# A change to a kernel

A Trainium2 kernel in Tile for eight cores. Each change is traced through the code before it is run; then its result is given, and at the end why.

## The inputs

From the reference program:

~~~python
kernel_name = 'mk_decoder_preln_d1_seqx_r4_195fe3'
~~~

The reference program's inputs, by name, type and shape, before any split over the cores:

~~~text
x: bfloat16 [16, 128, 1024]
ctx_4096: bfloat16 [16, 128, 1024]
L0_attn_Wq: bfloat16 [1024, 1024]
L0_attn_Wk: bfloat16 [1024, 256]
L0_attn_Wv: bfloat16 [1024, 256]
L0_attn_Wo: bfloat16 [1024, 1024]
L0_ffn_W_res: bfloat16 [16, 1024]
L0_ffn_W_pre: bfloat16 [4, 1024]
L0_ffn_W_post: bfloat16 [4, 1024]
L0_ffn_H_res_base: bfloat16 [4, 4]
L0_ffn_H_pre_base: bfloat16 [4]
L0_ffn_H_post_base: bfloat16 [4]
L0_ffn_gate: bfloat16 [1]
L0_ffn_W_branch: bfloat16 [256, 256]
~~~

## The kernel

This version passes the check below. Lines that stand in the diff are not repeated here, as marked.

~~~python
import numpy as np
import ml_dtypes
from concourse import mybir
from concourse import replica_groups as rg
F32 = mybir.dt.float32
BF = mybir.dt.bfloat16
ALU = mybir.AluOpType
# ... lines 8 to 14 stand in the diff
    return {"x": s, "ctx_4096": s}
def _consts():
    n = 128
    t = np.arange(n)
    I = np.eye(n)
    def fwd(freqs, even):
        m = np.zeros((n, n))
        ang = 2 * np.pi * np.outer(t, freqs) / n
        m[:, :64] = np.cos(ang)
        m[:, 64:] = -np.sin(ang)
        if even:
            m[:, 64] = (-1.0) ** t
        return m
    fe = np.arange(64)
    fo = np.arange(64) + 0.5
    Fe, Fo = fwd(fe, True), fwd(fo, False)
    sw = np.concatenate([np.arange(64, 128), np.arange(64)])
    def inv(freqs, even, conj_first, scale):
        g1 = np.zeros((n, n))
        g2 = np.zeros((n, n))
        ang = 2 * np.pi * np.outer(freqs, t) / n
        c, s = np.cos(ang) * 2 / n, np.sin(ang) * 2 / n
        g1[:64], g1[64:] = c, c
        sgn = 1.0 if conj_first else -1.0
        g2[:64], g2[64:] = sgn * s, -sgn * s
        if even:
            g1[0] = 1.0 / n
            g1[64] = (-1.0) ** t / n
            g2[0] = 0
            g2[64] = 0
        return g1 * scale, g2 * scale
    G1, G2 = inv(fe, True, True, 1.0)
    Ge1, Ge2 = inv(fe, True, False, 0.5)
    Go1, Go2 = inv(fo, False, False, 0.5)
    D = I.copy()
    D[127, :] -= 1.0
    sel = np.zeros((n, n))
    sel[127, :] = 1.0
    R = np.zeros((n, n))
    for b in range(4):
        for d in range(16):
            R[b * 32 + d + 16, b * 32 + d] = -1.0
            R[b * 32 + d, b * 32 + d + 16] = 1.0
    invf = 1.0 / (500000.0 ** (np.arange(0, 32, 2) / 32.0))
    ang = np.outer(np.tile(invf, 8), t)
    cos, sin = np.cos(ang), np.sin(ang)
    mN = np.where(t[None, :] > t[:, None], NEG, 0.0)
    mT = mN.T
    first = dict(ident=I, R=R, cos=cos, sin=sin, D=D, Fe=Fe, Fesw=Fe[:, sw], Fo=Fo, Fosw=Fo[:, sw])
    second = dict(mN=mN, mT=mT, G1=G1, G2=G2, Ge1=Ge1, Ge2=Ge2, Go1=Go1, Go2=Go2, sel=sel)
    return first, second
def kernel(tc, ins, outs):
    nc = tc.nc
    V, S, T, G = nc.vector, nc.scalar, nc.tensor, nc.gpsimd
    out = outs[0]
    first, second = _consts()
    pools = []
    def bfarr(d):
        return np.concatenate([d[k] for k in d], axis=1).astype(ml_dtypes.bfloat16)
    import contextlib
# ... lines 75 to 84 stand in the diff
        def mm(o, l, r, start, stop, **kw):
            T.matmul(o, l, r, start=start, stop=stop, skip_group_check=True, **kw)
        S.preload_act_table_set("natural_log_exp_and_others")
        eps = cp.tile([128, 2], F32, name="eps")
        V.memset(eps[:, 0:1], 1e-5)
        V.memset(eps[:, 1:2], 1.1920929e-07)
        wz = cp.tile([128, 512], BF, name="wz")
        V.memset(wz[:], 1.0)
        x = cp.tile([128, 2, 1024], BF, name="x")
        for b in range(2):
            nc.sync.dma_start(x[:, b], ins["x"][b])
        cst1 = cp.tile([128, 128 * len(first)], BF, name="cst1")
        c1 = nc.inline_tensor(bfarr(first), name="cst_first")
        G.dma_start(cst1[:], c1[:, :])
        cst2 = cp.tile([128, 128 * len(second)], BF, name="cst2")
        c2 = nc.inline_tensor(bfarr(second), name="cst_second")
        C = {}
        for i, k in enumerate(first):
            C[k] = cst1[:, i * 128 : (i + 1) * 128]
        for i, k in enumerate(second):
            C[k] = cst2[:, i * 128 : (i + 1) * 128]
        ident = C["ident"]
        wkk = cp.tile([128, 8, 256], BF, name="wkk")
        nc.sync.dma_start(wkk[:], ins["L0_attn_Wk"][:, :].rearrange("(a p) n -> p a n", p=128))
        wqv = ins["L0_attn_Wq"][:, :].rearrange("(a p) n -> p a n", p=128)
        wqs = []
        for a in range(4):
            wq = wqp.tile([128, 2, 1024], BF, name="wq")
            nc.sync.dma_start(wq[:], wqv[:, 2 * a : 2 * a + 2])
            wqs.append(wq)
        wv = cp.tile([128, 8, 256], BF, name="wv")
        nc.sync.dma_start(wv[:], ins["L0_attn_Wv"][:, :].rearrange("(a p) n -> p a n", p=128))
        nc.sync.dma_start(cst2[:], c2[:, :])
        ctx = cp.tile([128, 2, 1024], BF, name="ctx")
        for b in range(2):
            nc.sync.dma_start(ctx[:, b], ins["ctx_4096"][b])
        wo = big.tile([128, 8, 1024], BF, name="wo", offset=0)
        wov = ins["L0_attn_Wo"][:, :].rearrange("(a p) n -> p a n", p=128)
        for a in range(2):
            nc.sync.dma_start(wo[:, 4 * a : 4 * a + 4], wov[:, 4 * a : 4 * a + 4])
        wb = cp.tile([128, 2, 256], BF, name="wb")
        nc.sync.dma_start(wb[:], ins["L0_ffn_W_branch"][:, :].rearrange("(a p) n -> p a n", p=128))
        wc = cp.tile([24, 1024], BF, name="wc")
        nc.sync.dma_start(wc[0:16], ins["L0_ffn_W_res"][:, :])
        nc.sync.dma_start(wc[16:20], ins["L0_ffn_W_pre"][:, :])
        nc.sync.dma_start(wc[20:24], ins["L0_ffn_W_post"][:, :])
        base = cp.tile([128, 25], BF, name="base")
        nc.sync.dma_start(base[:, 0:16], ins["L0_ffn_H_res_base"][:, :].flatten().partition_broadcast(128))
        nc.sync.dma_start(base[:, 16:20], ins["L0_ffn_H_pre_base"][:].partition_broadcast(128))
        nc.sync.dma_start(base[:, 20:24], ins["L0_ffn_H_post_base"][:].partition_broadcast(128))
        nc.sync.dma_start(base[:, 24:25], ins["L0_ffn_gate"][:].partition_broadcast(128))
        wq2 = big.tile([128, 8, 2, 4, 128], BF, name="wq2", offset=16384)
        vO = cp.tile([128, 2, 8, 40], BF, name="vO")
        G.memset(vO[:], 1.0)
        warm = pb()
        for _ in range(12):
            mm(warm[:], wz[:, 0:128], wz[:], True, True)
        def ln_stats(src, tag):
            st = wk.tile([128, 2, 6], F32, name="st")
            for h in range(2):
                V.bn_stats(st[:, h], src[:, 512 * h : 512 * h + 512])
            mv = wk.tile([128, 2], F32, name="mv")
            V.bn_aggr(mv[:], st[:])
            lv = wk.tile([128, 1], F32, name="lv")
            S.activation(lv[:], mv[:, 1:2], AF.Ln, bias=eps[:, 0:1])
            rs = wk.tile([128, 1], F32, name="rs" + tag)
            S.activation(rs[:], lv[:], AF.Exp, scale=-0.5)
            nmr = wk.tile([128, 1], F32, name="nmr" + tag)
            V.scalar_tensor_tensor(nmr[:], mv[:, 0:1], -1.0, rs[:], ALU.mult, ALU.mult)
            return mv, rs, nmr
        xT = cp.tile([128, 8, 2, 128], BF, name="xT")
        for b in range(2):
            mv, rs, nmr = ln_stats(x[:, b], "1")
            xh = wk.tile([128, 1024], BF, name="xh", tag="s1")
            V.tensor_scalar(xh[:], x[:, b], rs[:], nmr[:], ALU.mult, ALU.add)
            pt = pb(BF)
            for k in range(8):
                T.transpose(pt[:, 128 * k : 128 * k + 128], xh[:, 128 * k : 128 * k + 128], ident)
            S.copy(xT[:, :, b], pt[:].rearrange("p (k t) -> p k t", k=8))
        for a in range(4):
            for i in range(2):
                for h in range(2):
                    V.tensor_copy(wq2[:, 2 * a + i, h].rearrange("p j (r d) -> p j r d", r=4), wqs[a][:, i, 512 * h : 512 * h + 512].rearrange("p (r j d) -> p j r d", r=4, j=4))
# ... lines 168 to 363 stand in the diff
            S.activation(s3[:, 2:3], s3[:, 1:2], AF.Exp, scale=-0.5)
# ... lines 365 to 411 stand in the diff
            V.tensor_tensor(rri[:], P4[:, 3, 1:4], PI4[:, 3, 0:3], op=ALU.mult)
            kr = wk.tile([128, 4, 4], F32, name="kr")
            kc = wk.tile([128, 4, 4], F32, name="kc")
            V.memset(kr[:], 0.0)
            V.memset(kc[:], 0.0)
            V.tensor_tensor(kr[:, :, 1:4], rr[:], rri[:].unsqueeze(1).to_broadcast([128, 4, 3]), op=ALU.mult)
            PT4 = P[:].rearrange("p (i j) -> p j i", i=4)
            PIT4 = PI[:].rearrange("p (i j) -> p j i", i=4)
            cc = wk.tile([128, 4, 3], F32, name="cc")
            V.tensor_tensor(cc[:], PT4[:, :, 0:3], PIT4[:, :, 1:4], op=ALU.mult)
            cci = wk.tile([128, 3], F32, name="cci")
            V.tensor_tensor(cci[:], PT4[:, 3, 1:4], PIT4[:, 3, 0:3], op=ALU.mult)
            V.tensor_tensor(kc[:, :, 1:4], cc[:], cci[:].unsqueeze(1).to_broadcast([128, 4, 3]), op=ALU.mult)
            vr = wk.tile([128, 4, 4], F32, name="vr")
            V.tensor_copy(vr[:], P4[:, 3].unsqueeze(1).to_broadcast([128, 4, 4]))
# ... lines 427 to 450 stand in the diff
            V.tensor_tensor_scan(s1[:].rearrange("p i j -> p (i j)"), kr[:].rearrange("p i j -> p (i j)"), vr[:].rearrange("p i j -> p (i j)"), initial=0.0, op0=ALU.mult, op1=ALU.add)
            ur = wk.tile([128, 4, 4], F32, name="ur")
            V.reciprocal(ur[:], s1[:, :, 3].unsqueeze(1).to_broadcast([128, 4, 4]))
            s2 = wk.tile([128, 4, 4], F32, name="s2")
# ... lines 455 to 461 stand in the diff
            ur = Hs[b, "u"]
            uv = wk.tile([128, 8], F32, name="uv")
            V.tensor_tensor(uv[:, 0:4], ur[:, 0], ab[:, 0:4], op=ALU.mult)
            V.tensor_tensor(uv[:, 4:8], vr[:, 0], ab[:, 4:8], op=ALU.mult)
            H = wk.tile([128, 4, 4], F32, name="H")
            V.tensor_tensor(H[:], P[:].rearrange("p (i j) -> p i j", i=4), uv[:, 0:4].unsqueeze(2).to_broadcast([128, 4, 4]), op=ALU.mult)
            H2 = wk.tile([128, 4, 4], F32, name="H2")
            V.tensor_tensor(H2[:], H[:], uv[:, 4:8].unsqueeze(1).to_broadcast([128, 4, 4]), op=ALU.mult)
            H3 = wk.tile([128, 16], BF, name="H3")
# ... lines 471 to 477 stand in the diff
                for i in (2 * h, 2 * h + 1):
                    cs = slice(256 * (i % 2), 256 * (i % 2) + 256)
                    dg = w4.tile([128, 4, 128], BF, name="dg")
                    V.tensor_tensor(dg[:], ident.unsqueeze(1).to_broadcast([128, 4, 128]), H3[:, 4 * i : 4 * i + 4].unsqueeze(2).to_broadcast([128, 4, 128]), op=ALU.mult)
# ... lines 482 to 505 stand in the diff
            for arm in tc.SwitchCoreId([mybir.EngineType.Pool, mybir.EngineType.SP], n=128):
                rank = arm.logical % 8
                dst = rg.logical_to_physical_core_id(arm.logical - rank, arm.node_id_4)
                peer = rg.CoreAddress.from_physical(dst)
                mask = rg.get_dma_mask_from_physical(arm.pa.phys, dst)
                for k, (b, h) in enumerate(pieces):
                    sl = slice(512 * h, 512 * h + 512)
                    cc.remote_dma(every[:, rank, b, sl], mine[b, h][:], remote_sem=cc.sems[k], pid=peer.pnc, routing_id=peer.rid, dma_engine_mask=mask)
                    if rank == 0:
                        n = sum(bin(rg.get_dma_mask_from_physical(rg.logical_to_physical_core_id(arm.logical + r, arm.node_id_4), dst)).count("1") for r in range(8))
                        cc.wait_inc(cc.sems[k], n, acquire=[every[:, :, b, sl]])
                        nc.sync.dma_start(orr[b][:, :, sl], every[:, :, b, sl])
~~~

## The check

Each version is built for the chip and then run in the instruction-level simulator with its race detector on. The run must end, and the outputs must be finite and agree with the reference within bounds. A version can fail by a data race, a semaphore race, a deadlock, NaN or inf, wrong values, a read of memory that it has not written, or a refusal by the build. The simulator fills memory that was never written with NaN and refuses most reads of bytes that still belong to an earlier tile. Tile gives a tile its slot at its first write; tiles of one tag take their slots in the order in which the code first writes them, while other ready work may be reordered; a deadlock over slots is found when the kernel is built. The race detector takes semaphore waits and drains, with what follows from them, as order. Queue order serves between TensorE's matmuls and transposes, except in the row-tile case below; on another engine it does not order a compute instruction's write after an earlier compute instruction's read, whatever the distance. It also counts as data races, when nothing orders them, two engines on one PSUM bank and 32-partition quadrant, reads included; two matmuls from different row tiles of one tiling mode into one bank and quadrant; and two Pool instructions in which different Q7 cores both read or both write the same 16 partitions, the cores being counted from each operand's start partition. A wait on an engine's compute instruction covers its earlier compute instructions. Most reads of SBUF or PSUM bytes last written under another tensor's name are refused, padding included.

## Change 1, to the kernel above

~~~diff
--- before.py
+++ after.py
@@ -8,7 +8,8 @@
 AF = mybir.ActivationFunctionType
 X = mybir.AxisListType.X
 NEG = -1.0e9
-LAG = 8
+ATT = ((10500, 15000), (19500, 24000))
+CTX = ((11000, 14500), (22000, 25000))
 CORES = [list(range(8))]
 def input_shard_spec():
     s = (("core_a", "core_b", "hbm"), None, None)
@@ -75,10 +76,12 @@
     with contextlib.ExitStack() as es:
         cp = es.enter_context(tc.sbuf_pool(name="cp", bufs=1))
         wk = es.enter_context(tc.sbuf_pool(name="wk", bufs=2))
+        w8 = es.enter_context(tc.sbuf_pool(name="w8", bufs=8))
         w4 = es.enter_context(tc.sbuf_pool(name="w4", bufs=4))
         big = es.enter_context(tc.sbuf_pool(name="big", bufs=1))
         wqp = es.enter_context(tc.sbuf_pool(name="wqp", bufs=4))
-        psB = es.enter_context(tc.psum_pool(name="psB", bufs=8))
+        psB = es.enter_context(tc.psum_pool(name="psB", bufs=6))
+        psX = es.enter_context(tc.psum_pool(name="psX", bufs=2))
         def pb(dt=F32):
             w = 512 if dt == F32 else 1024
             return psB.tile([128, w], dt, name="pb")
@@ -168,196 +171,261 @@
         cosb = C["cos"].unsqueeze(1).to_broadcast([128, 4, 128])
         sinb = C["sin"].unsqueeze(1).to_broadcast([128, 4, 128])
         qT = cp.tile([128, 8, 256], BF, name="qT")
+        kT = cp.tile([128, 2, 256], BF, name="kT")
         def rope(pq, dst):
-            qr = wk.tile([128, 512], BF, name="qr")
+            qr = w4.tile([128, 512], BF, name="qr")
             S.copy(qr[:], pq[:])
+            yield 700
             q3 = qr[:].rearrange("p (m t) -> p m t", t=128)
-            qc = wk.tile([128, 512], BF, name="qc")
-            qs = wk.tile([128, 512], BF, name="qs")
+            qc = w4.tile([128, 512], BF, name="qc")
+            qs = w4.tile([128, 512], BF, name="qs")
             V.tensor_tensor(qc[:].rearrange("p (m t) -> p m t", t=128), q3, cosb, op=ALU.mult)
             V.tensor_tensor(qs[:].rearrange("p (m t) -> p m t", t=128), q3, sinb, op=ALU.mult)
+            yield 900
             pr = pb()
             mm(pr[:], ident, qc[:], True, False)
             mm(pr[:], C["R"], qs[:], False, True)
-            dst(pr)
-        kT = cp.tile([128, 2, 256], BF, name="kT")
-        pk = pb()
-        for hf in range(2):
-            for a in range(8):
-                mm(pk[:, 256 * hf : 256 * hf + 256], wkk[:, a, 128 * hf : 128 * hf + 128], xT[:, a].rearrange("p b t -> p (b t)"), a == 0, a == 7)
-        def dk(pr):
-            S.copy(kT[:], pr[:].rearrange("p (h t) -> p h t", h=2))
-        rope(pk, dk)
-        for m2 in range(4):
+            yield 650
+            S.copy(dst, pr[:].rearrange("p (m t) -> p m t", m=2))
+        def t_k():
+            pk = pb()
+            for hf in range(2):
+                for a in range(8):
+                    mm(pk[:, 256 * hf : 256 * hf + 256], wkk[:, a, 128 * hf : 128 * hf + 128], xT[:, a].rearrange("p b t -> p (b t)"), a == 0, a == 7)
+            yield 2300
+            yield from rope(pk, kT[:])
+        def t_q(m2):
             pq = pb()
             for mi in range(2):
                 m = 2 * m2 + mi
                 for a in range(8):
                     mm(pq[:, 256 * mi : 256 * mi + 256], wq2[:, a, m // 4, m % 4], xT[:, a].rearrange("p b t -> p (b t)"), a == 0, a == 7)
-            def dq(pr, m2=m2):
-                S.copy(qT[:, 2 * m2 : 2 * m2 + 2], pr[:].rearrange("p (m t) -> p m t", m=2))
-            rope(pq, dq)
-        for b in range(2):
-            pv = pb()
-            for a in range(8):
-                mm(pv[:, 0:256], xT[:, a, b], wv[:, a], a == 0, a == 7)
-            S.copy(vO[:, b, :, 0:32], pv[:, 0:256].rearrange("p (g d) -> p g d", g=8))
+            yield 2300
+            yield from rope(pq, qT[:, 2 * m2 : 2 * m2 + 2])
+        def t_v():
+            for b in range(2):
+                pv = pb()
+                for a in range(8):
+                    mm(pv[:, 0:256], xT[:, a, b], wv[:, a], a == 0, a == 7)
+                yield 1200
+                S.copy(vO[:, b, :, 0:32], pv[:, 0:256].rearrange("p (g d) -> p g d", g=8))
         wcT = cp.tile([128, 8, 24], BF, name="wcT")
-        pw = pb(BF)
-        for k in range(8):
-            T.transpose(pw[:, 24 * k : 24 * k + 24], wc[0:24, 128 * k : 128 * k + 128], ident[0:24, 0:24])
-        V.tensor_copy(wcT[:], pw[:, 0:192].rearrange("p (k n) -> p k n", k=8))
         g1 = cp.tile([128, 4], F32, name="g1")
-        V.tensor_scalar(g1[:, 0:1], base[:, 24:25], -80.0, None, ALU.max)
-        S.activation(g1[:, 1:2], g1[:, 0:1], AF.Exp, scale=-1.0)
-        V.tensor_scalar(g1[:, 2:3], g1[:, 1:2], 1.0, None, ALU.add)
-        V.reciprocal(g1[:, 3:4], g1[:, 2:3])
         gi = cp.tile([128, 16], F32, name="gi")
-        G.memset(gi[:], 0.0)
         omg = cp.tile([128, 1], F32, name="omg")
-        V.tensor_scalar(omg[:], g1[:, 3:4], -1.0, 1.0, ALU.mult, ALU.add)
-        for i in range(4):
-            V.tensor_copy(gi[:, 5 * i : 5 * i + 1], omg[:])
+        def t_wc():
+            pw = pb(BF)
+            for k in range(8):
+                T.transpose(pw[:, 24 * k : 24 * k + 24], wc[0:24, 128 * k : 128 * k + 128], ident[0:24, 0:24])
+            V.tensor_copy(wcT[:], pw[:, 0:192].rearrange("p (k n) -> p k n", k=8))
+            V.tensor_scalar(g1[:, 0:1], base[:, 24:25], -80.0, None, ALU.max)
+            S.activation(g1[:, 1:2], g1[:, 0:1], AF.Exp, scale=-1.0)
+            V.tensor_scalar(g1[:, 2:3], g1[:, 1:2], 1.0, None, ALU.add)
+            V.reciprocal(g1[:, 3:4], g1[:, 2:3])
+            G.memset(gi[:], 0.0)
+            V.tensor_scalar(omg[:], g1[:, 3:4], -1.0, 1.0, ALU.mult, ALU.add)
+            for i in range(4):
+                V.tensor_copy(gi[:, 5 * i : 5 * i + 1], omg[:])
+            yield 500
         SC = 1.0 / np.sqrt(32.0)
         x1s, Hs = {}, {}
         mN = C["mN"].unsqueeze(1).to_broadcast([128, 4, 128])
         mT = C["mT"].unsqueeze(1).to_broadcast([128, 4, 128])
-        def attention(b):
+        cxT = {}
+        def t_att(b, hf):
             bs = slice(128 * b, 128 * b + 128)
-            cx = wk.tile([128, 1024], BF, name="cx")
-            ctxT = wk.tile([128, 8, 128], BF, name="ctxT")
-            for hf in range(2):
-                negm = wk.tile([128, 4, 4], BF, name="negm")
-                pn = [pb() for r in range(4)]
-                for r in range(4):
-                    mm(pn[r][:].rearrange("p (j k) -> p j k", j=4), ident, mN, True, False)
-                for j in range(4):
-                    for r in range(4):
-                        rs = slice(32 * r, 32 * r + 32)
-                        mm(pn[r][:, 128 * j : 128 * j + 128], qT[rs, 4 * hf + j, bs], kT[rs, hf, bs], False, j == 3, tile_position=(32 * r, 0))
-                for r in range(4):
-                    V.tensor_reduce(negm[:, r], pn[r][:].rearrange("p (j k) -> p j k", j=4), axis=X, op=ALU.max, negate=True)
-                pt = [pb() for r in range(4)]
-                for r in range(4):
-                    mm(pt[r][:].rearrange("p (j q) -> p j q", j=4), ident, mT, True, False)
-                    for j in range(4):
-                        mm(pt[r][:, 128 * j : 128 * j + 128], negm[:, r, j : j + 1].to_broadcast([128, 128]), ident, False, False)
+            if hf == 0:
+                cxT[b] = wk.tile([128, 8, 128], BF, name="ctxT")
+            ctxT = cxT[b]
+            cx = w4.tile([128, 512], BF, name="cx")
+            negm = w4.tile([128, 4, 4], BF, name="negm")
+            pn = [pb() for r in range(4)]
+            for r in range(4):
+                mm(pn[r][:].rearrange("p (j k) -> p j k", j=4), ident, mN, True, False)
+            for j in range(4):
                 for r in range(4):
                     rs = slice(32 * r, 32 * r + 32)
-                    mm(pt[r][:].rearrange("p (j q) -> p j q", j=4), kT[rs, hf, bs], qT[rs, 4 * hf : 4 * hf + 4, bs], False, True, tile_position=(32 * r, 0))
-                for rp in range(2):
-                    pc = pb()
-                    for ri in range(2):
-                        r = 2 * rp + ri
-                        PT = w4.tile([128, 512], BF, name="PT")
-                        S.activation(PT[:], pt[r][:], AF.Exp, scale=SC)
-                        for j in range(4):
-                            o = 33 * (4 * ri + j)
-                            mm(pc[:, o : o + 33], PT[:, 128 * j : 128 * j + 128], vO[:, b, 4 * hf + r, 0:33], True, True)
-                    pc3 = pc[:, 0:264].rearrange("p (e d) -> p e d", e=8)
-                    r8 = wk.tile([128, 8], F32, name="r8")
-                    V.reciprocal(r8[:], pc3[:, :, 32])
-                    c0 = 512 * hf + 256 * rp
-                    V.tensor_tensor(cx[:, c0 : c0 + 256].rearrange("p (e d) -> p e d", e=8), pc3[:, :, 0:32], r8[:].unsqueeze(2).to_broadcast([128, 8, 32]), op=ALU.mult)
-                tp = pb(BF)
-                for k in range(4):
-                    T.transpose(tp[:, 128 * k : 128 * k + 128], cx[:, 512 * hf + 128 * k : 512 * hf + 128 * k + 128], ident)
-                S.copy(ctxT[:, 4 * hf : 4 * hf + 4].rearrange("p a q -> p (a q)"), tp[:, 0:512])
+                    mm(pn[r][:, 128 * j : 128 * j + 128], qT[rs, 4 * hf + j, bs], kT[rs, hf, bs], False, j == 3, tile_position=(32 * r, 0))
+            yield 1700
+            for r in range(4):
+                V.tensor_reduce(negm[:, r], pn[r][:].rearrange("p (j k) -> p j k", j=4), axis=X, op=ALU.max, negate=True)
+            yield 700
+            pt = []
+            for r in range(4):
+                p = pb()
+                pt.append(p)
+                mm(p[:].rearrange("p (j q) -> p j q", j=4), ident, mT, True, False)
+                for j in range(4):
+                    mm(p[:, 128 * j : 128 * j + 128], negm[:, r, j : j + 1].to_broadcast([128, 128]), ident, False, False)
+                yield 600
+            for r in range(4):
+                rs = slice(32 * r, 32 * r + 32)
+                mm(pt[r][:].rearrange("p (j q) -> p j q", j=4), kT[rs, hf, bs], qT[rs, 4 * hf : 4 * hf + 4, bs], False, True, tile_position=(32 * r, 0))
+            yield 550
+            for rp in range(2):
+                PTs = []
+                for ri in range(2):
+                    PT = w8.tile([128, 512], BF, name="PT")
+                    S.activation(PT[:], pt[2 * rp + ri][:], AF.Exp, scale=SC)
+                    PTs.append(PT)
+                    yield 500
+                pc = pb()
+                for ri in range(2):
+                    r = 2 * rp + ri
+                    for j in range(4):
+                        o = 33 * (4 * ri + j)
+                        mm(pc[:, o : o + 33], PTs[ri][:, 128 * j : 128 * j + 128], vO[:, b, 4 * hf + r, 0:33], True, True)
+                yield 400
+                pc3 = pc[:, 0:264].rearrange("p (e d) -> p e d", e=8)
+                r8 = w4.tile([128, 8], F32, name="r8")
+                V.reciprocal(r8[:], pc3[:, :, 32])
+                c0 = 256 * rp
+                V.tensor_tensor(cx[:, c0 : c0 + 256].rearrange("p (e d) -> p e d", e=8), pc3[:, :, 0:32], r8[:].unsqueeze(2).to_broadcast([128, 8, 32]), op=ALU.mult)
+            yield 700
+            tp = pb(BF)
+            for k in range(4):
+                T.transpose(tp[:, 128 * k : 128 * k + 128], cx[:, 128 * k : 128 * k + 128], ident)
+            yield 400
+            S.copy(ctxT[:, 4 * hf : 4 * hf + 4].rearrange("p a q -> p (a q)"), tp[:, 0:512])
+            yield 650
+        def t_wo(b):
+            ctxT = cxT[b]
             x1 = wk.tile([128, 1024], BF, name="x1")
+            pxs = []
             for h in range(2):
                 sl = slice(512 * h, 512 * h + 512)
-                px = pb()
+                px = psX.tile([128, 512], F32, name="px")
+                pxs.append(px)
                 for m in range(8):
                     mm(px[:], ctxT[:, m], wo[:, m, sl], m == 0, m == 7)
+                    if m == 3:
+                        yield 1000
+                yield 1200
                 V.tensor_tensor(x1[:, sl], px[:], x[:, b, sl], op=ALU.add)
+            yield 700
             mv, rs, nmr = ln_stats(x1, "2")
+            yield 2200
             x2h = wk.tile([128, 1024], BF, name="x2h")
             V.tensor_scalar(x2h[:], x1[:], rs[:], nmr[:], ALU.mult, ALU.add)
             x1s[b] = (x1, x2h)
+            yield 600
         Vs = {}
         for nm in ("Fe", "Fesw", "Fo", "Fosw"):
-            Vs[nm] = cp.tile([128, 2, 1024], BF, name="V" + nm)
-        def ctxspec(b):
-            vp = wk.tile([128, 1024], BF, name="vp")
-            for h in range(2):
-                sl = slice(512 * h, 512 * h + 512)
+            for b in range(2):
+                for h in range(2):
+                    Vs[nm, b, h] = cp.tile([128, 512], BF, name="V%s%d%d" % (nm, b, h))
+        def t_ctx(b, h):
+            sl = slice(512 * h, 512 * h + 512)
+            vp = wk.tile([128, 512], BF, name="vp")
+            p = pb()
+            mm(p[:], C["D"], ctx[:, b, sl], True, True)
+            yield 500
+            S.copy(vp[:], p[:])
+            yield 700
+            for i, nm in enumerate(("Fe", "Fesw", "Fo", "Fosw")):
                 p = pb()
-                mm(p[:], C["D"], ctx[:, b, sl], True, True)
-                S.copy(vp[:, sl], p[:])
-            for i, nm in enumerate(Vs):
-                for h in range(2):
-                    sl = slice(512 * h, 512 * h + 512)
-                    p = pb()
-                    mm(p[:], C[nm], vp[:, sl], True, True)
-                    if (2 * i + h) % 3:
-                        S.copy(Vs[nm][:, b, sl], p[:])
-                    else:
-                        V.tensor_copy(Vs[nm][:, b, sl], p[:])
-        def xattn(b):
+                mm(p[:], C[nm], vp[:], True, True)
+                yield 400
+                if i % 2:
+                    S.copy(Vs[nm, b, h][:], p[:])
+                else:
+                    V.tensor_copy(Vs[nm, b, h][:], p[:])
+                yield 300
+        def t_xat(b, h):
             x1, x2h = x1s[b]
-            WT = wk.tile([128, 1024], BF, name="WT")
-            for h in range(2):
-                sl = slice(512 * h, 512 * h + 512)
-                A = wk.tile([128, 512], BF, name="A")
-                Bp = wk.tile([128, 512], BF, name="Bp")
+            sl = slice(512 * h, 512 * h + 512)
+            A = w4.tile([128, 512], BF, name="A")
+            Bp = w4.tile([128, 512], BF, name="Bp")
+            p = pb()
+            mm(p[:], C["Fe"], x2h[:, sl], True, True)
+            yield 450
+            qf = w4.tile([128, 512], BF, name="qf")
+            S.copy(qf[:], p[:])
+            yield 650
+            V.tensor_tensor(A[:], qf[:], Vs["Fe", b, h][:], op=ALU.mult)
+            V.tensor_tensor(Bp[:], qf[:], Vs["Fesw", b, h][:], op=ALU.mult)
+            yield 800
+            p = pb()
+            for c in range(4):
+                cs = slice(128 * c, 128 * c + 128)
+                mm(p[:, cs], A[:, cs], C["G1"], True, False)
+                mm(p[:, cs], Bp[:, cs], C["G2"], False, True)
+            yield 750
+            co = w4.tile([128, 4, 128], F32, name="co")
+            S.copy(co[:].rearrange("p c l -> p (c l)"), p[:])
+            yield 620
+            T9 = w4.tile([128, 4, 9], F32, name="T9")
+            R = w4.tile([128, 4, 128], F32, name="R")
+            for c in range(4):
+                V.max(T9[:, c, 0:8], co[:, c])
+            yield 850
+            for c in range(4):
+                V.match_replace(R[:, c], T9[:, c, 0:8], co[:, c], -3.0e38)
+            yield 850
+            V.tensor_reduce(T9[:, :, 8], R[:], axis=X, op=ALU.max)
+            yield 730
+            d9 = w4.tile([128, 4, 9], F32, name="d9")
+            V.tensor_tensor(d9[:], T9[:], T9[:, :, 0:1].to_broadcast([128, 4, 9]), op=ALU.subtract)
+            yield 230
+            e9 = w4.tile([128, 4, 9], F32, name="e9")
+            S.activation(e9[:], d9[:], AF.Exp)
+            yield 260
+            s9 = w4.tile([128, 4], F32, name="s9")
+            V.tensor_reduce(s9[:], e9[:], axis=X, op=ALU.add)
+            yield 230
+            l9 = w4.tile([128, 4], F32, name="l9")
+            S.activation(l9[:], s9[:], AF.Ln)
+            yield 240
+            nb = w4.tile([128, 4], F32, name="nb")
+            V.scalar_tensor_tensor(nb[:], T9[:, :, 0], -1.0, l9[:], ALU.mult, ALU.subtract)
+            yield 200
+            Ws = []
+            for c in range(4):
+                E = w8.tile([128, 128], BF, name="E")
+                S.activation(E[:], co[:, c], AF.Exp, bias=nb[:, c : c + 1])
+                yield 300
+                W = w8.tile([128, 128], BF, name="W")
+                V.scalar_tensor_tensor(W[:], co[:, c], T9[:, c, 8:9], E[:], ALU.is_ge, ALU.mult)
+                Ws.append(W)
+            yield 500
+            pt = pb(BF)
+            for c in range(4):
+                T.transpose(pt[:, 128 * c : 128 * c + 128], Ws[c][:], ident)
+            yield 400
+            WT = w4.tile([128, 512], BF, name="WT")
+            S.copy(WT[:], pt[:, 0:512])
+            yield 650
+            px = psX.tile([128, 512], F32, name="px")
+            mm(px[:], C["sel"], ctx[:, b, sl], True, False)
+            ps = []
+            for f in ("e", "o"):
                 p = pb()
-                mm(p[:], C["Fe"], x2h[:, sl], True, True)
-                qf = wk.tile([128, 512], BF, name="qf")
-                S.copy(qf[:], p[:])
-                V.tensor_tensor(A[:], qf[:], Vs["Fe"][:, b, sl], op=ALU.mult)
-                V.tensor_tensor(Bp[:], qf[:], Vs["Fesw"][:, b, sl], op=ALU.mult)
-                p = pb()
-                for c in range(4):
-                    cs = slice(128 * c, 128 * c + 128)
-                    mm(p[:, cs], A[:, cs], C["G1"], True, False)
-                    mm(p[:, cs], Bp[:, cs], C["G2"], False, True)
-                co = wk.tile([128, 4, 128], F32, name="co")
-                S.copy(co[:].rearrange("p c l -> p (c l)"), p[:])
-                T9 = wk.tile([128, 4, 9], F32, name="T9")
-                R = wk.tile([128, 4, 128], F32, name="R")
-                for c in range(4):
-                    V.max(T9[:, c, 0:8], co[:, c])
-                    V.match_replace(R[:, c], T9[:, c, 0:8], co[:, c], -3.0e38)
-                V.tensor_reduce(T9[:, :, 8], R[:], axis=X, op=ALU.max)
-                d9 = wk.tile([128, 4, 9], F32, name="d9")
-                V.tensor_tensor(d9[:], T9[:], T9[:, :, 0:1].to_broadcast([128, 4, 9]), op=ALU.subtract)
-                e9 = wk.tile([128, 4, 9], F32, name="e9")
-                S.activation(e9[:], d9[:], AF.Exp)
-                s9 = wk.tile([128, 4], F32, name="s9")
-                V.tensor_reduce(s9[:], e9[:], axis=X, op=ALU.add)
-                l9 = wk.tile([128, 4], F32, name="l9")
-                S.activation(l9[:], s9[:], AF.Ln)
-                nb = wk.tile([128, 4], F32, name="nb")
-                V.scalar_tensor_tensor(nb[:], T9[:, :, 0], -1.0, l9[:], ALU.mult, ALU.subtract)
-                pt = pb(BF)
-                for c in range(4):
-                    E = w4.tile([128, 128], BF, name="E")
-                    S.activation(E[:], co[:, c], AF.Exp, bias=nb[:, c : c + 1])
-                    W = w4.tile([128, 128], BF, name="W")
-                    V.scalar_tensor_tensor(W[:], co[:, c], T9[:, c, 8:9], E[:], ALU.is_ge, ALU.mult)
-                    T.transpose(pt[:, 128 * c : 128 * c + 128], W[:], ident)
-                S.copy(WT[:, sl], pt[:, 0:512])
-            x2 = wk.tile([128, 1024], BF, name="x2")
-            for h in range(2):
-                sl = slice(512 * h, 512 * h + 512)
-                px = pb()
-                mm(px[:], C["sel"], ctx[:, b, sl], True, False)
-                for f in ("e", "o"):
-                    p = pb()
-                    mm(p[:], C["F" + f], WT[:, sl], True, True)
-                    wf = wk.tile([128, 512], BF, name="wf")
-                    S.copy(wf[:], p[:])
-                    for i, sw in ((1, ""), (2, "sw")):
-                        pr = wk.tile([128, 512], BF, name="pr%d" % i)
-                        V.tensor_tensor(pr[:], wf[:], Vs["F" + f + sw][:, b, sl], op=ALU.mult)
-                        mm(px[:], C["G%s%d" % (f, i)], pr[:], False, f == "o" and i == 2)
-                V.tensor_tensor(x2[:, sl], px[:], x1[:, sl], op=ALU.add)
-            Hs[b] = x2
-        def ffn_a(b):
-            x2 = Hs[b]
+                mm(p[:], C["F" + f], WT[:], True, True)
+                ps.append(p)
+            yield 600
+            for fi, f in enumerate(("e", "o")):
+                wf = w4.tile([128, 512], BF, name="wf")
+                S.copy(wf[:], ps[fi][:])
+                yield 550
+                prs = []
+                for i, sw in ((1, ""), (2, "sw")):
+                    pr = w4.tile([128, 512], BF, name="pr%d" % i)
+                    V.tensor_tensor(pr[:], wf[:], Vs["F" + f + sw, b, h][:], op=ALU.mult)
+                    prs.append(pr)
+                yield 500
+                for i in (1, 2):
+                    mm(px[:], C["G%s%d" % (f, i)], prs[i - 1][:], False, f == "o" and i == 2)
+            yield 750
+            if (b, "x2") not in Hs:
+                Hs[b, "x2"] = wk.tile([128, 1024], BF, name="x2")
+            V.tensor_tensor(Hs[b, "x2"][:, sl], px[:], x1[:, sl], op=ALU.add)
+            yield 750
+        def t_ffa(b):
+            x2 = Hs[b, "x2"]
             mv, rs, nmr = ln_stats(x2, "3")
             x3 = wk.tile([128, 1024], BF, name="x3")
             V.tensor_scalar(x3[:], x2[:], rs[:], nmr[:], ALU.mult, ALU.add)
+            yield 3000
             s3 = wk.tile([128, 4], F32, name="s3")
             V.scalar_tensor_tensor(s3[:, 0:1], mv[:, 1:2], rs[:], rs[:], ALU.mult, ALU.mult)
             S.activation(s3[:, 1:2], s3[:, 0:1], AF.Ln, bias=eps[:, 1:2])
@@ -365,47 +433,65 @@
             pt = pb(BF)
             for k in range(8):
                 T.transpose(pt[:, 128 * k : 128 * k + 128], x3[:, 128 * k : 128 * k + 128], ident)
-            x3T = wk.tile([128, 1024], BF, name="x3T", tag="s1")
+            yield 700
+            x3T = wk.tile([128, 1024], BF, name="x3T", bufs=2)
             S.copy(x3T[:], pt[:])
+            yield 1100
             pl = pb()
             for k in range(8):
                 mm(pl[:, 0:24], x3T[:, 128 * k : 128 * k + 128], wcT[:, k], k == 0, k == 7)
+            yield 350
             L = wk.tile([128, 24], F32, name="L")
             V.scalar_tensor_tensor(L[:], pl[:, 0:24], s3[:, 2:3], base[:, 0:24], ALU.mult, ALU.add)
             L44 = L[:, 0:16].rearrange("p (i j) -> p i j", i=4)
+            yield 180
             rm = wk.tile([128, 6], F32, name="rm")
             V.tensor_reduce(rm[:], L[:].rearrange("p (i j) -> p i j", i=6), axis=X, op=ALU.max)
+            yield 180
             Z1 = wk.tile([128, 24], F32, name="Z1")
             V.tensor_tensor(Z1[:].rearrange("p (i j) -> p i j", i=6), L[:].rearrange("p (i j) -> p i j", i=6), rm[:].unsqueeze(2).to_broadcast([128, 6, 4]), op=ALU.subtract)
+            yield 180
             E1 = wk.tile([128, 24], F32, name="E1")
             S.activation(E1[:, 0:16], Z1[:, 0:16], AF.Exp, scale=10.0)
             S.activation(E1[:, 16:24], Z1[:, 16:24], AF.Exp)
+            yield 180
             r1 = wk.tile([128, 6], F32, name="r1")
             V.tensor_reduce(r1[:], E1[:].rearrange("p (i j) -> p i j", i=6), axis=X, op=ALU.add)
+            yield 180
             r2 = wk.tile([128, 6], F32, name="r2")
             V.reciprocal(r2[:], r1[:])
+            yield 180
             cm = wk.tile([128, 4], F32, name="cm")
             V.tensor_reduce(cm[:], Z1[:, 0:16].rearrange("p (i j) -> p j i", i=4), axis=X, op=ALU.max)
+            yield 180
             Z2 = wk.tile([128, 16], F32, name="Z2")
             Z24 = Z2[:].rearrange("p (i j) -> p i j", i=4)
             V.tensor_tensor(Z24, Z1[:, 0:16].rearrange("p (i j) -> p i j", i=4), cm[:].unsqueeze(1).to_broadcast([128, 4, 4]), op=ALU.subtract)
+            yield 180
             E2 = wk.tile([128, 16], F32, name="E2")
             S.activation(E2[:], Z2[:], AF.Exp, scale=10.0)
+            yield 180
             hpp = wk.tile([128, 8], F32, name="hpp")
             V.tensor_tensor(hpp[:].rearrange("p (i j) -> p i j", i=2), E1[:, 16:24].rearrange("p (i j) -> p i j", i=2), r2[:, 4:6].unsqueeze(2).to_broadcast([128, 2, 4]), op=ALU.mult)
+            yield 180
             E3 = wk.tile([128, 16], F32, name="E3")
             V.tensor_tensor(E3[:].rearrange("p (i j) -> p i j", i=4), E2[:].rearrange("p (i j) -> p i j", i=4), r2[:, 0:4].unsqueeze(2).to_broadcast([128, 4, 4]), op=ALU.mult)
+            yield 180
             c1 = wk.tile([128, 4], F32, name="c1")
             V.tensor_reduce(c1[:], E3[:].rearrange("p (i j) -> p j i", i=4), axis=X, op=ALU.add)
+            yield 180
             c2 = wk.tile([128, 4], F32, name="c2")
             V.reciprocal(c2[:], c1[:])
+            yield 180
             P = wk.tile([128, 16], F32, name="P")
             V.tensor_tensor(P[:].rearrange("p (i j) -> p i j", i=4), E3[:].rearrange("p (i j) -> p i j", i=4), c2[:].unsqueeze(1).to_broadcast([128, 4, 4]), op=ALU.mult)
             V.tensor_scalar(P[:], P[:], 1.0e-16, None, ALU.max)
+            yield 180
             PI = wk.tile([128, 16], F32, name="PI")
             V.reciprocal(PI[:], P[:])
             P4 = P[:].rearrange("p (i j) -> p i j", i=4)
             PI4 = PI[:].rearrange("p (i j) -> p i j", i=4)
+            yield 180
             rr = wk.tile([128, 4, 3], F32, name="rr")
             V.tensor_tensor(rr[:], P4[:, :, 0:3], PI4[:, :, 1:4], op=ALU.mult)
             rri = wk.tile([128, 3], F32, name="rri")
@@ -427,24 +513,34 @@
             ab = wk.tile([128, 8], F32, name="ab")
             V.tensor_scalar(ab[:, 0:4], PI4[:, :, 3], P[:, 15:16], None, ALU.mult)
             V.tensor_copy(ab[:, 4:8], PI4[:, 3, :])
+            Hs[b] = [None, x3, P, kr, kc, vr, ab]
+            Hs[b, "pp"] = (x2, hpp)
+        def t_pp(b):
+            x3 = Hs[b][1]
+            x2, hpp = Hs[b, "pp"]
             dpre = wk.tile([128, 4, 128], BF, name="dpre")
             dpost = wk.tile([128, 4, 128], BF, name="dpost")
             for n in range(4):
                 G.tensor_scalar(dpre[:, n], ident, hpp[:, n : n + 1], None, ALU.mult)
             for n in range(4):
                 G.tensor_scalar(dpost[:, n], ident, hpp[:, 4 + n : 5 + n], None, ALU.mult)
+            yield 5000
             pp = pb()
             for c in range(2):
                 for n in range(4):
                     mm(pp[:, 128 * c : 128 * c + 128], x3[:, 256 * n + 128 * c : 256 * n + 128 * c + 128], dpre[:, n], n == 0, n == 3)
+            yield 700
             xp = wk.tile([128, 256], BF, name="xp")
             S.copy(xp[:], pp[:, 0:256])
+            yield 500
             py = pb()
             for c in range(2):
                 mm(py[:, 0:256], xp[:, 128 * c : 128 * c + 128], wb[:, c], c == 0, c == 1)
+            yield 600
             y = wk.tile([128, 256], BF, name="y")
             S.copy(y[:], py[:, 0:256])
-            Hs[b] = ((x2, dpost, y), x3, P, kr, kc, vr, ab)
+            Hs[b][0] = (x2, dpost, y)
+            yield 500
         def sink_step(b):
             px, x3, P, kr, kc, vr, ab = Hs[b]
             s1 = wk.tile([128, 4, 4], F32, name="s1")
@@ -455,7 +551,7 @@
             V.tensor_tensor_scan(s2[:].rearrange("p i j -> p (i j)"), kc[:].rearrange("p i j -> p (i j)"), ur[:].rearrange("p i j -> p (i j)"), initial=0.0, op0=ALU.mult, op1=ALU.add)
             vn = wk.tile([128, 4, 4], F32, name="vn")
             V.reciprocal(vn[:], s2[:, :, 3].unsqueeze(1).to_broadcast([128, 4, 4]))
-            Hs[b] = (px, x3, P, kr, kc, vn, ab)
+            Hs[b][5] = vn
             Hs[b, "u"] = ur
         def ffn_b(b):
             px, x3, P, kr, kc, vr, ab = Hs[b]
@@ -471,7 +567,7 @@
             V.scalar_tensor_tensor(H3[:], H2[:].rearrange("p i j -> p (i j)"), g1[:, 3:4], gi[:], ALU.mult, ALU.add)
             x2, dpost, y = px
             for h in range(2):
-                po = pb()
+                po = psX.tile([128, 512], F32, name="px")
                 mm(po[:], ident, x2[:, 512 * h : 512 * h + 512], True, False)
                 for i in (2 * h, 2 * h + 1):
                     mm(po[:, 256 * (i % 2) : 256 * (i % 2) + 256], dpost[:, i], y[:], False, False)
@@ -482,24 +578,62 @@
                     for j in range(4):
                         mm(po[:, cs], dg[:, j], x3[:, 256 * j : 256 * j + 256], False, j == 3)
                 S.copy(mine[(b, h)][:], po[:])
-        attention(0)
-        ctxspec(0)
-        attention(1)
-        xattn(0)
-        ctxspec(1)
-        ffn_a(0)
-        xattn(1)
-        ffn_a(1)
+        mine = {(b, h): cp.tile([128, 512], BF, name="mine%d%d" % (b, h)) for b in range(2) for h in range(2)}
+        def t_sink(b):
+            for it in range(49):
+                sink_step(b)
+                yield 1010
+        def t_ffb(b):
+            ffn_b(b)
+            yield 3000
+        tasks = {}
+        def task(name, gen, deps=(), at=0):
+            tasks[name] = [gen, list(deps), at]
+        task("k", t_k())
+        task("v", t_v(), at=8800)
+        for m2 in range(4):
+            task("q%d" % m2, t_q(m2), at=2200 * (m2 + 1))
+        task("wc", t_wc(), at=20000)
+        for b in range(2):
+            for hf in range(2):
+                task("att%d%d" % (b, hf), t_att(b, hf), ["k", "v", "q%d" % (2 * hf), "q%d" % (2 * hf + 1)] + (["att%d0" % b] if hf else []) , at=ATT[b][hf])
+            for h in range(2):
+                task("ctx%d%d" % (b, h), t_ctx(b, h), at=CTX[b][h])
+            task("wo%d" % b, t_wo(b), ["att%d0" % b, "att%d1" % b])
+        for b in range(2):
+            for h in range(2):
+                task("xat%d%d" % (b, h), None, ["wo%d" % b, "ctx%d%d" % (b, h)])
+                tasks["xat%d%d" % (b, h)].append((t_xat, (b, h), 2500 * h))
+            task("ffa%d" % b, None, ["xat%d0" % b, "xat%d1" % b])
+            tasks["ffa%d" % b].append((t_ffa, (b,), 0))
+            task("pp%d" % b, None, ["ffa%d" % b, "wc"])
+            tasks["pp%d" % b].append((t_pp, (b,), 0))
+            task("sink%d" % b, None, ["ffa%d" % b])
+            tasks["sink%d" % b].append((t_sink, (b,), 0))
+            task("ffb%d" % b, None, ["sink%d" % b, "pp%d" % b])
+            tasks["ffb%d" % b].append((t_ffb, (b,), 0))
+        done, run, seq = {}, [], 0
+        while tasks or run:
+            for name in list(tasks):
+                t = tasks[name]
+                if all(d in done for d in t[1]):
+                    vt = max([t[2]] + [done[d] for d in t[1]])
+                    gen = t[0]
+                    if len(t) > 3:
+                        gen = t[3][0](*t[3][1])
+                        vt += t[3][2]
+                    run.append([vt, seq, name, gen])
+                    seq += 1
+                    del tasks[name]
+            run.sort(key=lambda r: (r[0], r[1]))
+            r = run[0]
+            dt = next(r[3], None)
+            if dt is None:
+                done[r[2]] = r[0]
+                run.pop(0)
+            else:
+                r[0] += dt
         every = big.tile([128, 8, 2, 1024], BF, name="every", offset=0)
-        mine = {(b, h): cp.tile([128, 512], BF, name="mine%d%d" % (b, h)) for b in range(2) for h in range(2)}
-        for it in range(49 + LAG):
-            if it < 49:
-                sink_step(0)
-            if it == 49:
-                ffn_b(0)
-            if it >= LAG:
-                sink_step(1)
-        ffn_b(1)
         orr = out[:, :, :].rearrange("(r b) p n -> b p r n", b=2)
         pieces = [(b, h) for b in range(2) for h in range(2)]
         with tc.collective(replica_groups=CORES, shared_outs=[every[:]], sems=4) as cc:
~~~

### Trace

1. The hunks in order.
- Constants: `LAG` goes; `ATT`, `CTX` are virtual start times.
- Pools: new SBUF pool `w8` (8 slots); `psB` drops from 8 banks to 6; new `psX` with 2 banks, tag `px`.
- `rope` becomes a generator; `qr`, `qc`, `qs` move to `w4`; `t_k`, `t_q`, `t_v`, `t_wc` wrap the projections and gate constants.
- `t_att(b, hf)`: `cx` is a [128, 512] tile per half; `PT` in `w8`; `pn`, `pt`, `pc`, `tp` remain tag `pb`.
- `t_wo`: `px` from `psX`.
- `Vs` is split into 16 tiles; `t_ctx`, `t_xat` work per (b, h); `px` from `psX`.
- `t_ffa`: yields; `x3T` loses tag `s1`, gains `bufs=2`.
- `t_pp` is split off; `Hs[b]` becomes a list; `po` comes from `psX`.
- A virtual-time loop interleaves the generators, which fixes the trace order.

2. PSUM total: 6 + 2 = 8 banks. The Trainium skill, "PSUM — Partial Sum Buffer", gives 8 banks of 2 KiB per partition; `pb` and `px` are 2 KiB each, so the pools fit.

3. SBUF per partition. `cp`: `wz` 1, `x` 4, `cst1` 2.25, `cst2` 2.25, `wkk` 4, `wv` 4, `ctx` 4, `qT` 4, `kT` 1, `xT` 4, `Vs` 16, `mine` 4, `wb` 1, `wc` 2, `vO` 1.25, small ones 1: about 56 KiB. `big` 32, `wqp` 16. `w4`, one slot of each tag: `qr`, `qc`, `qs`, `cx`, `A`, `Bp`, `qf`, `WT`, `wf`, `pr1`, `pr2`, `dg` 12, `co` and `R` 4, small ones under 1; times 4 is about 68. `w8`: 1.5 × 8 = 12. `wk`: six 2 KiB tags (`s1`, `ctxT`, `x1`, `x2h`, `x2`, `x3`), `x3T` 2, `vp`, `dpre`, `dpost`, `xp`+`y` 1 each: 18, doubled 36, plus small tiles near 3. The sum is about 223 − that needs a recheck: 56 + 32 + 16 + 68 + 12 + 39 = 223 KiB.

4. Recheck of step 3. `cp`: 1+4+2.25+2.25+4+4+4+4+1+4+16+4+1+2+1.25 = 54.75 KiB. `big`: `wo` at offset 0 is 16 KiB, `wq2` at 16384 is 16 KiB, `every` at offset 0 is 8×2×1024×2 = 32 KiB, so 32. `wqp`: 4 × 4 = 16. `w4`: (12 + 4) × 4 = 64, plus `T9`, `d9`, `e9` at 144 bytes and smaller ones, about 2. `w8`: `PT` 1, `E` 0.25, `W` 0.25, times 8 = 12. `wk`: 18 × 2 = 36. Total without the small `wk` and `cp` tiles: 54.75 + 32 + 16 + 66 + 12 + 36 = 216.75 KiB.

5. Against the limit. The Trainium skill, "SBUF — State Buffer", gives 224 KiB active per partition and about 208 KiB usable once the 16 KiB descriptor scratch is reserved. The kernel issues a GpSimd DMA (`G.dma_start(cst1[:], c1[:, :])`), which needs that scratch. With every tag holding all its slots at once, 216.75 KiB exceeds 208 by nearly 9 KiB before small tiles. All pools stay open in one `ExitStack` to the end. Outside `big`, no printed line shows slots of different tags sharing bytes.

6. Does the passing code fit by the same count? `cp` is the same, 54.75; `big` 32; `wqp` 16; `w4` held `PT`, `dg`, `E`, `W`: 2.5 × 4 = 10; `wk` held `s1`, `cx`, `ctxT`, `x1`, `x2h`, `vp`, `WT`, `x2`, `x3`, `co`, `R` at 2 each (22), `qr`, `qc`, `qs`, `A`, `Bp`, `qf`, `wf`, `pr1`, `pr2`, `dpre`, `dpost`, `xp`+`y` at 1 each (12): 34 × 2 = 68. The total is 181 KiB, which fits. The change adds about 36 KiB and crosses the limit.

7. Slot order of `pb`, run by hand. A generator's next segment is traced at its virtual time. `k`: `pk` at 0, copy at 2300, `pr` at 3900, read at 4550. `q0`..`q3` start at 2200, 4400, 6600, 8800; each `pq` is read 2300 later, each `pr` is written at +3900 and read at +4550. `q3`: `pq` 8800 to 11100, `pr` 12700 to 13350. `v`: `pv` 8800 to 10000, then 10000 to 11200; done at 11200. At most four are live here.

8. `att00` waits on `v` and starts at 11200: four `pn`, reduced at 12900. `ctx00` starts at 11000: `p` read at 11500, next `p` written at 12200, read at 12600. `q2`'s `pr` lives 10500 to 11150. At 11200: `ctx00`'s `p`, possibly `pv`, four `pn`: six. At 12700: four `pn` and `q3`'s `pr`: five. At 12900 `ctx00` (lower `seq`) writes first: six. No seventh yet.

9. `att00` writes `pt` at 13600, 14200, 14800, 15400; their readers are traced from 16550 (`pt[0]`), 17050, then 17950, 18450. `ctx01` runs from 14500 with one tile at a time. `att01` starts only after `att00` ends: 16550 + 500 + 500 + 400 = 17950, + 1400 = 19350, + 700 + 400 + 650 = 21100. At 17550 `pc` joins `pt[2]`, `pt[3]`; counts stay at five or less.

10. `att10` has `at=19500` and does not depend on `att00`: four `pn` 19500 to 21200, `tp` of `att00` 20050 to 20450, `pw` at 20000 read at once. At 21100 `att01` writes four more `pn`, while the readers of `att10`'s four are traced at 21200. Eight tiles want six slots. Is this a cycle? The third and fourth mask matmuls of `att01` need slots freed by `V.tensor_reduce` of `att10`, which depend only on matmuls traced at 19500. The reduces of `att01` come at 22800, after. That one resolves.

11. Further on: `att01`'s `pn` hold four slots until 22800. `att10` writes `pt[0]` at 21900, `ctx10` a tile at 22000, `pt[1]` at 22500. These wait on reduces that need only earlier-written tiles. Later `att10`'s `pt` (21900 to 23700) interleave with `att01`'s (23500, 24100, 24700, 25300) and `att11` waits for `att10`. `att10`'s four precede `att01`'s second, so its final `kT` matmuls at 24300 can run, and the exps behind them free slots. A cycle needs six live tiles all blocked on a seventh; around 24100 these are four of `att10`, two of `att01`, and `att10` needs no more until its exps. The later overlaps with `xat` were not run to the end; a slot cycle there is possible, not shown.

12. `wcT`: `t_ffa` has no task dependency on `wc`, but `t_wc` is traced whole at 20000, long before. `g1`, `gi` likewise precede `ffn_b`. `Hs[b][0]` is set by `t_pp`, which `ffb` depends on. `kT`, `qT`, `vO` are written before `done` is recorded. `psX`: each `px` is freed by a reader needing only its own matmuls and `pb` tiles.

13. Weighing. The space count of steps 4 and 5 does not depend on the schedule: about 217 KiB and more against about 208 usable, or near 221 against 224 if the scratch were not charged. The slot deadlock of step 11 is only possible. The forecast is a refusal at build for lack of SBUF space.

Verdict before the run: the build refuses it (chance of passing: 20 in 100).

### Result

The version was refused by the build.

~~~text
ValueError: Not enough space for pool "wqp" with 16 kb per partition, max_allocated=0 in MemoryType.SB. There was 2.125 kb per partition left
Pool allocated at kernel.py:96
~~~

## Trying a fix

Steps 4, 5 and 13 found it. The pool `wqp` asks 16 KiB where 2.125 remain, so 13.875 must go. Each `w4` slot set costs at least 16, and the trace order never holds more than two tiles of a printed `w4` tag, except `w8`'s own tags.

~~~diff
--- before.py
+++ after.py
@@ -78,5 +78,5 @@
         wk = es.enter_context(tc.sbuf_pool(name="wk", bufs=2))
         w8 = es.enter_context(tc.sbuf_pool(name="w8", bufs=8))
-        w4 = es.enter_context(tc.sbuf_pool(name="w4", bufs=4))
+        w4 = es.enter_context(tc.sbuf_pool(name="w4", bufs=3))
         big = es.enter_context(tc.sbuf_pool(name="big", bufs=1))
         wqp = es.enter_context(tc.sbuf_pool(name="wqp", bufs=4))
~~~

Dropping one slot set frees at least 16 KiB: 2.125 + 16 = 18.125, above the 16 that `wqp` wants. Two `xat` tasks at most hold `co` or `T9` together and two `att` tasks hold `cx`, so three slots suffice. The hidden risk is `psB` with six banks, where `att10`, `att01` and `ctx11` want eight; the readers that free them appear independent of the waiting tiles. Chance of passing: 76 in 100.

The patched version passed the check.

The run confirms that dropping one slot set of `w4` makes the pools fit, and that three slots there and six banks in `psB` raise no slot deadlock; the patched version was not run on a chip. The patch cures the fault. It gives up the fourth slot of every `w4` tag, that of `dg` included, which had four before the change. The schedule, `w8`, `psX` and the split tiles stay.

## Why change 1 failed

Each tag in a pool gets `bufs` slots sized to its largest tile, and slots of different tags, those placed with `offset=` apart, share nothing while every pool stays open in one `ExitStack`. The usable limit is in the Trainium skill, "SBUF — State Buffer". Before the change `w4` held four tags of 2.5 KiB in all, and most working tiles sat in `wk` with two slots. By the trace's count the change takes `w4` from 10 KiB to about 66, adds 12 in `w8` and takes 32 from `wk`. A refusal names the pool that finds no room, and `wqp` is the last SBUF pool opened; its own size did not change.

On a chip. The build refuses this version, so no program exists and nothing reaches a chip.

The trace in hindsight. Steps 4 and 5 decided it: 216.75 KiB against about 208. The real shortfall is about 5 KiB more than the 8.75 counted, likely the small tiles left out and padding. The refusal settles step 13's doubt: the full 224 KiB was not available.

Step 11 miscounts at 24100: "four of `att10`, two of `att01`" omits the `ctx10` tile written at 23900 and read at 24300, so seven want six slots. Its conclusion holds. The slot cycle it left open is absent from the patched version, which keeps the same PSUM pools and task times; the message for the failing version reports only space and says nothing of slots. Step 12 also says too little of `psX`: the matmuls into `px` in `t_xat` need `wf`, `pr1` and `pr2`, and those into `po` need `dg`, all slots of `w4`, and not only `pb` tiles.

To carry over. When a change moves tiles into a pool with more `bufs` or gives them new names, add up tag size × `bufs` over all open SBUF pools (for tiles placed with `offset=`, the bytes that they span together, as step 4 does for `big`) and compare with about 208 KiB per partition. The pool named in the refusal may be only the last one opened, not the one that grew.
